# A change to a kernel

A Trainium2 kernel in Tile for eight cores. Each change is traced through the code before it is run; then its result is given, and at the end why.

## The inputs

From the reference program:

~~~python
kernel_name = 'mk_vit_tower_postln_d1_tok_img1024_r4_32d1c8'
~~~

The reference program's inputs, by name, type and shape, before any split over the cores:

~~~text
x: bfloat16 [16, 3, 96, 96]
L0_tok_ln1_w: bfloat16 [768]
L0_tok_W: bfloat16 [256, 768]
L0_tok_ln2_w: bfloat16 [256]
L0_attn_Wq: bfloat16 [2048, 256]
L0_attn_Wk: bfloat16 [2048, 256]
L0_attn_Wv: bfloat16 [2048, 256]
L0_attn_Wo: bfloat16 [256, 2048]
L0_attn_lambda_q1: bfloat16 [8, 128]
L0_attn_lambda_k1: bfloat16 [8, 128]
L0_attn_lambda_q2: bfloat16 [8, 128]
L0_attn_lambda_k2: bfloat16 [8, 128]
L0_attn_rms_scale: bfloat16 [256]
L0_ffn_Wg: bfloat16 [256, 8]
L0_ffn_W1: bfloat16 [8, 256, 352]
L0_ffn_W2: bfloat16 [8, 256, 352]
L0_ffn_W3: bfloat16 [8, 352, 256]
L0_ffn_Ws1: bfloat16 [256, 704]
L0_ffn_Ws2: bfloat16 [256, 704]
L0_ffn_Ws3: bfloat16 [704, 256]
~~~

## The kernel

This version passes the check below.

~~~python
import math
import ml_dtypes
import numpy as np
import concourse.tile as tile
from concourse import mybir
BF = mybir.dt.bfloat16
F32 = mybir.dt.float32
FH = mybir.dt.float16
ACT = mybir.ActivationFunctionType
ALU = mybir.AluOpType
AX = mybir.AxisListType
CORES = ("core_a", "core_b", "hbm")
G8 = [list(range(8))]
EPS = 1e-5
T = 72
LAMBDA_INIT = 0.8 - 0.6 * math.exp(-0.3)
SCALING = 1.0 / math.sqrt(128.0)
def input_shard_spec():
    return {
        "x": (CORES, None, None, None),
        "L0_tok_W": (CORES, None),
        "L0_attn_Wq": (CORES, None),
        "L0_attn_Wk": (CORES, None),
        "L0_attn_Wv": (CORES, None),
        "L0_attn_Wo": (None, CORES),
        "L0_attn_lambda_q1": (CORES, None),
        "L0_attn_lambda_k1": (CORES, None),
        "L0_attn_lambda_q2": (CORES, None),
        "L0_attn_lambda_k2": (CORES, None),
    }
def _posemb():
    dim = 256
    y, x = np.meshgrid(np.arange(6, dtype=np.float32), np.arange(6, dtype=np.float32), indexing="ij")
    omega = np.arange(dim // 4, dtype=np.float32) / np.float32(dim // 4 - 1)
    omega = (1.0 / np.float32(10000.0) ** omega).astype(np.float32)
    y = y.reshape(-1)[:, None] * omega[None, :]
    x = x.reshape(-1)[:, None] * omega[None, :]
    pe = np.concatenate([np.sin(x), np.cos(x), np.sin(y), np.cos(y)], axis=1).astype(np.float32)
    return np.concatenate([pe, pe], axis=0)
def _perm():
    m = np.zeros((128, 272), np.float32)
    m[:, 0:128] = np.eye(128)
    for b in range(2):
        for c in range(3):
            for i in range(6):
                for h in range(2):
                    m[((b * 3 + c) * 6 + i) * 2 + h, 128 + ((c * 2 + h) * 2 + b) * 6 + i] = 1.0
    for i in range(2):
        for q in range(36):
            m[64 * i + q, 200 + 36 * i + q] = 1.0
    return m.astype(ml_dtypes.bfloat16)
def kernel(tc: tile.TileContext, ins: dict, outs: list) -> None:
    nc = tc.nc
    out = outs[0]
    PE, V, S, P, SY = nc.tensor, nc.vector, nc.scalar, nc.gpsimd, nc.sync
    pe_d = nc.inline_tensor(_posemb(), name="posemb_tab")
    id_d = nc.inline_tensor(_perm(), name="ident_tab")
    ALLE = {mybir.EngineType.PE, mybir.EngineType.Activation, mybir.EngineType.DVE, mybir.EngineType.SP}
    with (
        tc.sbuf_pool(name="sb", bufs=1) as sb,
        tc.psum_pool(name="ps", bufs=5) as pp,
        tc.psum_pool(name="long", bufs=2) as lpool,
        tc.psum_pool(name="warm", bufs=1) as wp,
        tc.manual_schedule(engines=ALLE),
    ):
        def st(shape, dt, name):
            return sb.tile(shape, dt, name=name)
        def ps(shape, dt, name):
            return pp.tile(shape, dt, name=name, tag="bank")
        def psl(shape, dt, name):
            return lpool.tile(shape, dt, name=name, tag="lbank")
        xs = st([72, 8, 96], BF, "xs")
        SY.dma_start(out=xs[:], in_=ins["x"][:].flatten().rearrange("(q p w) -> q p w", q=72, p=8))
        idp = st([128, 272], BF, "idp")
        S.dma_start(out=idp[:], in_=id_d[:])
        idb = idp[:, 0:128]
        wn = st([32, 768], BF, "wn")
        SY.dma_start(out=wn[:], in_=ins["L0_tok_W"][:, :])
        vecs = st([6, 128], BF, "vecs")
        S.dma_start(out=vecs[:], in_=ins["L0_tok_ln1_w"].rearrange("(a b) -> a b", b=128))
        wqn = st([128, 2, 256], BF, "wqn")
        wkn = st([128, 2, 256], BF, "wkn")
        wvn = st([128, 2, 256], BF, "wvn")
        won = st([128, 2, 256], BF, "won")
        for w, k in ((wqn, "q"), (wkn, "k"), (wvn, "v"), (won, "o")):
            SY.dma_start(out=w[:], in_=ins["L0_attn_W" + k].rearrange("(c p) d -> p c d", p=128))
        vec2 = st([6, 128], BF, "vec2")
        P.dma_start(out=vec2[0:2, :], in_=ins["L0_attn_rms_scale"].rearrange("(a b) -> a b", b=128))
        g2 = st([T, 256], BF, "g2")
        pe = st([T, 256], F32, "pe")
        SY.dma_start(out=g2[:], in_=ins["L0_tok_ln2_w"][:].partition_broadcast(T))
        SY.dma_start(out=pe[:], in_=pe_d[:])
        for i, k in enumerate(("q1", "k1", "q2", "k2")):
            SY.dma_start(out=vec2[2 + i : 3 + i, :], in_=ins["L0_attn_lambda_" + k][:, :])
        wg = st([128, 2, 8], BF, "wg")
        SY.dma_start(out=wg[:], in_=ins["L0_ffn_Wg"].rearrange("(c p) d -> p c d", p=128))
        ws1 = st([128, 2, 704], BF, "ws1")
        ws2 = st([128, 2, 704], BF, "ws2")
        ws3 = st([128, 6, 256], BF, "ws3")
        w1 = st([128, 2, 8, 352], BF, "w1")
        w2 = st([128, 2, 8, 352], BF, "w2")
        w3 = st([128, 8, 3, 256], BF, "w3")
        def gate_loads(tile_ap):
            V.memset(tile_ap, 0.0)
        def load_shared():
            SY.dma_start(out=ws1[:], in_=ins["L0_ffn_Ws1"].rearrange("(c p) d -> p c d", p=128))
            SY.dma_start(out=ws2[:], in_=ins["L0_ffn_Ws2"].rearrange("(c p) d -> p c d", p=128))
        def load_up(w, key, e0, ne):
            for c in range(2):
                src = ins[key][e0 : e0 + ne, 128 * c : 128 * c + 128, :].rearrange("e p h -> p e h")
                SY.dma_start(out=w[:, c, e0 : e0 + ne, :], in_=src)
        def load_down(e0, ne):
            for k in range(2):
                src = ins["L0_ffn_W3"][e0 : e0 + ne, 128 * k : 128 * k + 128, :].rearrange("e p d -> p e d")
                SY.dma_start(out=w3[:, e0 : e0 + ne, k, :], in_=src)
            src = ins["L0_ffn_W3"][e0 : e0 + ne, 256:352, :].rearrange("e p d -> p e d")
            SY.dma_start(out=w3[0:96, e0 : e0 + ne, 2, :], in_=src)
        def load_shared_down():
            SY.dma_start(out=ws3[:, 0:5, :], in_=ins["L0_ffn_Ws3"][0:640, :].rearrange("(c p) d -> p c d", p=128))
            SY.dma_start(out=ws3[0:64, 5, :], in_=ins["L0_ffn_Ws3"][640:704, :])
        load_shared()
        junk = st([128, 512], BF, "junk")
        V.memset(junk[:], 1.0)
        ones = junk[:, 0:128]
        on32 = st([128, 128], F32, "on32")
        P.memset(on32[:], 1.0)
        S.preload_act_table_set("natural_log_exp_and_others")
        avg = st([128, 128], BF, "avg")
        V.memset(avg[:], 1.0 / 256)
        epc = st([128, 1], F32, "epc")
        V.memset(epc[:], EPS)
        ablk = [st([128, 8, T], FH, f"ablk{s}") for s in range(2)]
        P.memset(ablk[0][:], 0.0)
        V.memset(ablk[1][:], 0.0)
        wps = wp.tile([128, 512], F32, name="wps")
        def warm(n, cols=512):
            for _ in range(n):
                PE.matmul(wps[:, 0:cols], ones, junk[:, 0:cols], start=True, stop=True)
        warm(4)
        xr = st([72, 6, 8, 16], BF, "xr")
        V.tensor_copy(xr[:], xs[:].rearrange("q p (j w) -> q j p w", j=6))
        gv_ps = ps([128, 6], BF, "gv_ps")
        wt_ps = ps([128, 6, 32], BF, "wt_ps")
        for dc in range(6):
            PE.transpose(wt_ps[:, dc, :], wn[:, 128 * dc : 128 * dc + 128], idb[0:32, 0:32])
        PE.transpose(gv_ps[:], vecs[:], idb[0:6, 0:6])
        gv = st([128, 6], F32, "gv")
        V.tensor_scalar_mul(gv[:], gv_ps[:], -1.0)
        wm = st([128, 6, 32], FH, "wm")
        V.tensor_tensor(wm[:], wt_ps[:], gv[:].unsqueeze(2).to_broadcast([128, 6, 32]), ALU.mult)
        wa = st([128, 8, 6, 32], FH, "wa")
        with tc.collective(replica_groups=G8, shared_outs=[wa[:]], sems=1) as cc:
            inc = cc.remote_dma_broadcast_einops(wa[:], wm[:], remote_sem=cc.sems[0], repeat="R p c f -> S p R c f")
            cc.wait_inc(cc.sems[0], inc, acquire=[wa[:]])
        xt_ps = ps([128, 6, 12, 6], F32, "xt_ps")
        for j in range(6):
            PE.matmul(xt_ps[:, :, :, j], xr[:, j].rearrange("q p w -> q (p w)"), idp[0:72, 128:200], start=True, stop=True)
        xt = st([128, 6, T], BF, "xt")
        S.copy(xt[:], xt_ps[:].rearrange("p a b j -> p a (b j)"))
        warm(1)
        def wtrans_pe(src, nm):
            t_ps = ps([128, 2, 256], BF, nm + "_ps")
            for c in range(2):
                for ec in range(2):
                    PE.transpose(t_ps[:, c, 128 * ec : 128 * ec + 128], src[:, ec, 128 * c : 128 * c + 128], idb)
            return t_ps
        tq = wtrans_pe(wqn, "wqT")
        mu_ps = ps([128, T], F32, "mu_ps")
        for dc in range(6):
            PE.matmul(mu_ps[:], avg[:], xt[:, dc, :], start=dc == 0, stop=dc == 5)
        xc = st([128, 6, T], FH, "xc")
        xq = st([128, 6, T], BF, "xq")
        V.scalar_tensor_tensor(xc[:], mu_ps[:].unsqueeze(1).to_broadcast([128, 6, T]), 1.0 / 3, xt[:], ALU.mult, ALU.subtract)
        wqT = st([128, 2, 256], FH, "wqT")
        wkT = st([128, 2, 256], FH, "wkT")
        wvT = st([128, 2, 256], FH, "wvT")
        woT = st([128, 2, 256], FH, "woT")
        tk = wtrans_pe(wkn, "wkT")
        tv = wtrans_pe(wvn, "wvT")
        S.copy(wqT[:], tq[:])
        S.activation(xq[:], xc[:], ACT.Square)
        S.copy(wkT[:], tk[:])
        S.copy(wvT[:], tv[:])
        idh = st([128, 128], FH, "idh")
        V.tensor_copy(idh[:], idb)
        warm(3)
        z_ps = psl([T, 256], F32, "z_ps")
        for dc in range(6):
            PE.matmul(z_ps[:], xc[:, dc, :], wa[:, :, dc, :], start=dc == 0, stop=dc == 5)
        q_ps = psl([T, 1], F32, "q_ps")
        for dc in range(6):
            PE.matmul(q_ps[:], xq[:, dc, :], ones[:, 0:1], start=dc == 0, stop=dc == 5)
        epx = st([T, 1], F32, "epx")
        to = wtrans_pe(won, "woT")
        gw_ps = ps([128, 6], BF, "gw_ps")
        PE.transpose(gw_ps[:], vec2[:], idb[0:6, 0:6])
        rsc = st([128, 2], F32, "rsc")
        def ln_stats(src, eps_ap, nm):
            stt = st([T, 6], F32, nm + "_st")
            V.bn_stats(stt[:], src)
            if nm == "l2":
                V.tensor_scalar(epx[:], q_ps[:], EPS / 768, EPS * EPS, ALU.mult, ALU.add)
            mv = st([T, 2], F32, nm + "_mv")
            V.bn_aggr(mv[:], stt[:])
            lnv = st([T, 1], F32, nm + "_ln")
            S.activation(lnv[:], mv[:, 1:2], ACT.Ln, bias=eps_ap)
            r = st([T, 1], F32, nm + "_r")
            S.activation(r[:], lnv[:], ACT.Exp, scale=-0.5)
            return mv, r
        mv, r = ln_stats(z_ps[:], epx[:], "l2")
        zt = st([T, 256], F32, "zt")
        V.scalar_tensor_tensor(zt[:], z_ps[:], mv[:, 0:1], g2[:], ALU.subtract, ALU.mult)
        hb = st([T, 256], FH, "hb")
        V.scalar_tensor_tensor(hb[:], zt[:], r[:], pe[:], ALU.mult, ALU.add)
        lv = st([128, 6], F32, "lv")
        V.tensor_copy(lv[:], gw_ps[:])
        lp = st([128, 2], F32, "lp")
        V.tensor_tensor(lp[:], lv[:, 2::2], lv[:, 3::2], ALU.mult)
        V.tensor_scalar_mul(rsc[:], lv[:, 0:2], 1.0 - LAMBDA_INIT)
        warm(6)
        def gather_T(src, nm):
            t_ps = ps([128, 2, T], FH, nm + "_ps")
            for c in range(2):
                PE.transpose(t_ps[:, c, :], src[:, 128 * c : 128 * c + 128], idh[0:T, 0:T])
            mine = st([128, 2, T], FH, nm + "_mine")
            V.tensor_copy(mine[:], t_ps[:])
            al = st([128, 8, 2, T], FH, nm + "_all")
            with tc.collective(replica_groups=G8, shared_outs=[al[:]], sems=1) as cc:
                inc = cc.remote_dma_broadcast_einops(al[:], mine[:], remote_sem=cc.sems[0], repeat="R p c f -> S p R c f")
                cc.wait_inc(cc.sems[0], inc, acquire=[al[:]])
            return mine, al
        _, ha = gather_T(hb, "h")
        gate_loads(w1[0:1, 0, 0, 0:1])
        load_up(w1, "L0_ffn_W1", 0, 4)
        load_up(w1, "L0_ffn_W1", 4, 4)
        load_up(w2, "L0_ffn_W2", 0, 4)
        load_up(w2, "L0_ffn_W2", 4, 4)
        ls_ps = ps([128, 2], F32, "ls_ps")
        PE.matmul(ls_ps[:], on32[:], lp[:], start=True, stop=True)
        le = st([128, 2], F32, "le")
        for c in range(2):
            S.mul(woT[:, c, :], to[:, c, :], rsc[:, c : c + 1])
        S.activation(le[:], ls_ps[:], ACT.Exp)
        warm(3)
        m_ps = ps([128, 2, 256], F32, "m_ps")
        for c in range(2):
            for ec in range(2):
                PE.matmul(m_ps[:, c, :], wvn[:, ec, 128 * c : 128 * c + 128], woT[:, ec, :], start=ec == 0, stop=ec == 1)
        mm_ = st([128, 2, 256], FH, "mm")
        S.copy(mm_[:], m_ps[:])
        s_ps = [psl([128, 8, 36], F32, f"s{s}_ps") for s in range(2)]
        V.memset(s_ps[0][:], 0.0)
        V.memset(s_ps[1][:], 0.0)
        warm(2)
        nl = st([128, 1], F32, "nl")
        V.scalar_tensor_tensor(nl[:], le[:, 1:2], -LAMBDA_INIT, le[:, 0:1], ALU.add, ALU.subtract)
        den = st([128, 1], F32, "den")
        V.scalar_tensor_tensor(den[:], nl[:], -1.0, nl[:], ALU.mult, ALU.max)
        V.tensor_scalar(den[:], den[:], 1.0, None, ALU.add)
        il = st([128, 1], F32, "il")
        V.reciprocal(il[:], den[:])
        sel = [st([128, T], FH, f"sel{s}") for s in range(2)]
        V.tensor_scalar(sel[0][:], idp[:, 200:272], il[:], None, ALU.mult)
        V.tensor_scalar(sel[1][:], idp[:, 200:272], il[:], nl[:], ALU.mult, ALU.mult)
        leps = st([128, 1], F32, "leps")
        V.tensor_scalar(leps[:], il[:], il[:], EPS, ALU.mult, ALU.mult)
        qk = {n: st([128, 8, T], FH, n) for n in ("q0", "k0", "q1", "k1")}
        vT = st([128, 2, 8, T], FH, "vT")
        vw = st([T, 8, 256], FH, "vw")
        gm = st([T, 8, T], FH, "gm")
        def proj(n, hf, eng):
            sl = slice(4 * hf, 4 * hf + 4)
            w = {"q": wqT, "k": wkT, "v": wvT}[n[0]]
            sx = int(n[1])
            a_ps = ps([128, 4, T], F32, f"{n}_ps")
            for c in range(2):
                PE.matmul(a_ps[:], w[:, c, 128 * sx : 128 * sx + 128], ha[:, sl, c, :], start=c == 0, stop=c == 1)
            dst = vT[:, sx, sl, :] if n[0] == "v" else qk[n][:, sl, :]
            if eng is S:
                S.copy(dst, a_ps[:])
            else:
                eng.tensor_copy(dst, a_ps[:])
        def vw_bank(b):
            v_ps = ps([T, 2, 256], F32, "v_ps")
            for k in range(2):
                for c in range(2):
                    PE.matmul(v_ps[:, k, :], ha[:, 2 * b + k, c, :], mm_[:, c, :], start=c == 0, stop=c == 1)
            return v_ps
        def vw_evac(b, v_ps):
            S.copy(vw[:, 2 * b : 2 * b + 2, :], v_ps[:])
        def gram(hf, eng):
            g_ps = ps([T, 4, T], F32, "g_ps")
            for k in range(4):
                for ec in range(2):
                    PE.matmul(g_ps[:, k, :], vT[:, ec, 4 * hf + k, :], vT[:, ec, 4 * hf + k, :], start=ec == 0, stop=ec == 1)
            if eng is S:
                S.mul(gm[:, 4 * hf : 4 * hf + 4, :], g_ps[:], 1.0 / 256)
            else:
                eng.tensor_scalar_mul(gm[:, 4 * hf : 4 * hf + 4, :], g_ps[:], 1.0 / 256)
        mx = st([128, 2, 8], F32, "mx")
        dd = st([128, 2, 8, 36], F32, "dd")
        prob = st([128, 2, 8, 36], FH, "prob")
        sm = st([128, 2, 8], F32, "sm")
        rr = st([128, 2, 8], F32, "rr")
        A, B, AB = slice(0, 4), slice(4, 8), slice(0, 8)
        def scores(s):
            q, k = qk[f"q{s}"], qk[f"k{s}"]
            for R in range(8):
                for i in range(2):
                    PE.matmul(s_ps[s][64 * i : 64 * i + 36, R, :], q[:, R, 36 * i : 36 * i + 36], k[:, R, 36 * i : 36 * i + 36], start=True, stop=True)
        def smax(s, sl):
            V.reduce_max(mx[:, s, sl], s_ps[s][:, sl], axis=AX.X)
        def ssub(s, sl):
            n = sl.stop - sl.start
            V.tensor_tensor(dd[:, s, sl], s_ps[s][:, sl], mx[:, s, sl].unsqueeze(2).to_broadcast([128, n, 36]), ALU.subtract)
        def ex(s, sl):
            S.activation(prob[:, s, sl], dd[:, s, sl], ACT.Exp, scale=SCALING)
        def ssum(s, sl):
            V.reduce_sum(sm[:, s, sl], prob[:, s, sl], axis=AX.X)
        def norm(s, sl, eng):
            n = sl.stop - sl.start
            for i in range(2):
                eng.tensor_tensor(
                    ablk[s][64 * i : 64 * i + 36, sl, 36 * i : 36 * i + 36],
                    prob[64 * i : 64 * i + 36, s, sl],
                    rr[64 * i : 64 * i + 36, s, sl].unsqueeze(2).to_broadcast([36, n, 36]),
                    ALU.mult,
                )
        proj("q0", 0, S)
        proj("k0", 0, V)
        proj("q0", 1, S)
        proj("k0", 1, V)
        proj("q1", 0, S)
        proj("k1", 0, V)
        scores(0)
        smax(0, AB)
        proj("q1", 1, S)
        proj("k1", 1, S)
        ssub(0, AB)
        ex(0, AB)
        proj("v0", 0, S)
        scores(1)
        proj("v1", 0, S)
        smax(1, A)
        smax(1, B)
        ssub(1, A)
        ssub(1, B)
        ssum(0, AB)
        V.reciprocal(rr[:, 0], sm[:, 0])
        norm(0, AB, P)
        proj("v0", 1, S)
        ex(1, A)
        ex(1, B)
        proj("v1", 1, S)
        gram(0, S)
        gram(1, S)
        ssum(1, A)
        ssum(1, B)
        V.reciprocal(rr[:, 1], sm[:, 1])
        norm(1, A, V)
        norm(1, B, V)
        v_ps = [vw_bank(b) for b in range(4)]
        for b in range(4):
            vw_evac(b, v_ps[b])
        at = st([T, 8, T], FH, "at")
        at_ps = [ps([T, 4, T], F32, f"at_ps{hf}") for hf in range(2)]
        ga_ps = [psl([T, 4, T], F32, f"ga_ps{hf}") for hf in range(2)]
        pr = st([T, 8, T], FH, "pr")
        y_ps = [None] * 4
        def at_mm(hf):
            for k in range(4):
                for s in range(2):
                    PE.matmul(at_ps[hf][:, k, :], ablk[s][:, 4 * hf + k, :], sel[s][:], start=s == 0, stop=s == 1)
        def ga_mm(hf):
            for k in range(4):
                R = 4 * hf + k
                PE.matmul(ga_ps[hf][:, k, :], gm[:, R, :], at[:, R, :], start=True, stop=True)
        def y_bank(b):
            y_ps[b] = ps([T, 2, 256], F32, "y_ps")
            for k in range(2):
                PE.matmul(y_ps[b][:, k, :], at[:, 2 * b + k, :], vw[:, 2 * b + k, :], start=True, stop=True)
        at_mm(0)
        V.tensor_copy(at[:, A], at_ps[0][:])
        at_mm(1)
        ga_mm(0)
        S.copy(at[:, B], at_ps[1][:])
        V.tensor_tensor(pr[:, A], at[:, A], ga_ps[0][:], ALU.mult)
        y_bank(0)
        ga_mm(1)
        V.tensor_tensor(pr[:, B], at[:, B], ga_ps[1][:], ALU.mult)
        y_bank(1)
        y_bank(2)
        ss_ps = ps([T, 8], F32, "ss_ps")
        for R in range(8):
            PE.matmul(ss_ps[:, R : R + 1], pr[:, R, :], ones[0:T, 0:1], start=True, stop=True)
        y_bank(3)
        ssc = st([T, 8], F32, "ssc")
        V.tensor_scalar(ssc[:], ss_ps[:], 0.0, None, ALU.max)
        lnr = st([T, 8], F32, "lnr")
        S.activation(lnr[:], ssc[:], ACT.Ln, bias=leps[0:T])
        ri = st([T, 8], F32, "ri")
        S.activation(ri[:], lnr[:], ACT.Exp, scale=-0.5)
        ysend = st([T, 8, 256], FH, "ysend")
        V.tensor_tensor(ysend[:, 0:2, :], y_ps[0][:], ri[:, 0:2].unsqueeze(2).to_broadcast([T, 2, 256]), ALU.mult)
        for k in range(2):
            S.mul(ysend[:, 2 + k, :], y_ps[1][:, k, :], ri[:, 2 + k : 3 + k])
        V.tensor_tensor(ysend[:, 4:6, :], y_ps[2][:], ri[:, 4:6].unsqueeze(2).to_broadcast([T, 2, 256]), ALU.mult)
        S.mul(ysend[:, 6, :], y_ps[3][:, 0, :], ri[:, 6:7])
        V.tensor_scalar(ysend[:, 7, :], y_ps[3][:, 1, :], ri[:, 7:8], None, ALU.mult)
        gate_loads(w3[0:1, 0, 0, 0:1])
        gate_loads(ws3[0:1, 0, 0:1])
        load_shared_down()
        load_down(0, 8)
        yr = st([T, 8, 256], FH, "yr")
        with tc.collective(replica_groups=G8, shared_outs=[yr[:]], sems=1) as cc:
            inc = cc.remote_dma_broadcast_einops(yr[:], ysend[:], remote_sem=cc.sems[0], rearrange="R p S f -> S p R f")
            cc.wait_inc(cc.sems[0], inc, acquire=[yr[:]])
        a_ps = ps([T, 256], F32, "acc_ps")
        PE.matmul(a_ps[:], idh[0:T, 0:T], hb[:], start=True, stop=False)
        warm(7)
        for R in range(8):
            PE.matmul(a_ps[:], idh[0:T, 0:T], yr[:, R, :], start=False, stop=R == 7)
        mv2, r2 = ln_stats(a_ps[:], epc[0:T], "lm")
        S.preload_act_table_set("silu_and_others")
        h2b = st([T, 256], FH, "h2b")
        V.tensor_scalar(h2b[:], a_ps[:], mv2[:, 0:1], r2[:], ALU.subtract, ALU.mult)
        warm(7)
        ht_ps = ps([128, 2, T], FH, "ht_ps")
        for c in range(2):
            PE.transpose(ht_ps[:, c, :], h2b[:, 128 * c : 128 * c + 128], idh[0:T, 0:T])
        h2m = st([128, 2, T], FH, "h2m")
        V.tensor_copy(h2m[:], ht_ps[:])
        lg_ps = ps([T, 8], F32, "lg_ps")
        for c in range(2):
            PE.matmul(lg_ps[:], h2m[:, c, :], wg[:, c, :], start=c == 0, stop=c == 1)
        def shared_chunk(m):
            n = 128 if m < 5 else 64
            sl = slice(128 * m, 128 * m + n)
            return (lambda c: ws1[:, c, sl]), (lambda c: ws2[:, c, sl]), None, (lambda d: ws3[0:n, m, 128 * d : 128 * d + 128]), n
        def expert_chunk(e, k):
            n = 128 if k < 2 else 96
            sl = slice(128 * k, 128 * k + n)
            return (lambda c: w1[:, c, e, sl]), (lambda c: w2[:, c, e, sl]), e, (lambda d: w3[0:n, e, k, 128 * d : 128 * d + 128]), n
        groups = [
            [shared_chunk(m) for m in range(5)],
            [shared_chunk(5)],
            [expert_chunk(e, k) for e in range(0, 3) for k in range(2)],
            [expert_chunk(e, 2) for e in range(0, 4)],
            [expert_chunk(e, k) for e in range(3, 6) for k in range(2)],
            [expert_chunk(e, k) for e in range(6, 8) for k in range(2)],
            [expert_chunk(e, 2) for e in range(4, 8)],
        ]
        NG = len(groups)
        sg = [st([128, len(g), T], BF, f"sg{i}") for i, g in enumerate(groups)]
        hid = [st([128, len(g), T], BF, f"hid{i}") for i, g in enumerate(groups)]
        h2g = st([128, 8, 2, T], FH, "h2g")
        fT = [psl([128, T], F32, f"fT{d}") for d in range(2)]
        def up_g(i):
            g, n = groups[i], groups[i][0][4]
            g_ps = ps([128, len(g), T], F32, f"g_ps{i}")
            for k, ch in enumerate(g):
                for c in range(2):
                    PE.matmul(g_ps[0:n, k, :], ch[0](c), h2m[:, c, :], start=c == 0, stop=c == 1)
            S.activation(sg[i][0:n], g_ps[0:n], ACT.Silu)
        def up_u(i):
            g, n = groups[i], groups[i][0][4]
            u_ps = ps([128, len(g), T], F32, f"u_ps{i}")
            for k, ch in enumerate(g):
                for c in range(2):
                    rhs = h2m[:, c, :] if ch[2] is None else h2g[:, ch[2], c, :]
                    PE.matmul(u_ps[0:n, k, :], ch[1](c), rhs, start=c == 0, stop=c == 1)
            V.tensor_tensor(hid[i][0:n], sg[i][0:n], u_ps[0:n], ALU.mult)
        def down(i):
            g, n = groups[i], groups[i][0][4]
            for k, ch in enumerate(g):
                for d in range(2):
                    PE.matmul(fT[d][:], ch[3](d), hid[i][0:n, k, :], start=i == 0 and k == 0, stop=i == NG - 1 and k == len(g) - 1)
        up_g(0)
        up_g(1)
        top = st([T, 8], F32, "top")
        V.max(top[:], lg_ps[:])
        nb = st([T, 1], F32, "nb")
        V.tensor_scalar(nb[:], top[:, 0:1], top[:, 1:2], -0.5, ALU.add, ALU.mult)
        msk = st([T, 8], F32, "msk")
        V.tensor_scalar(msk[:], lg_ps[:], top[:, 1:2], 0.5, ALU.is_ge, ALU.mult)
        th = st([T, 8], F32, "th")
        S.activation(th[:], lg_ps[:], ACT.Tanh, bias=nb[:])
        gw = st([T, 8], FH, "gw")
        V.scalar_tensor_tensor(gw[:], th[:], 1.0, msk[:], ALU.add, ALU.mult)
        up_u(0)
        up_u(1)
        up_g(2)
        up_g(3)
        for hf in range(2):
            wb_ps = ps([128, 4, T], F32, "wb_ps")
            for k in range(4):
                e = 4 * hf + k
                PE.matmul(wb_ps[:, k, :], gw[:, e : e + 1].to_broadcast([T, 128]), idh[0:T, 0:T], start=True, stop=True)
            V.tensor_tensor(
                h2g[:, 4 * hf : 4 * hf + 4, :, :],
                h2m[:].unsqueeze(1).to_broadcast([128, 4, 2, T]),
                wb_ps[:].unsqueeze(2).to_broadcast([128, 4, 2, T]),
                ALU.mult,
            )
        up_g(4)
        down(0)
        down(1)
        up_g(5)
        up_g(6)
        S.preload_act_table_set("natural_log_exp_and_others")
        up_u(2)
        up_u(3)
        up_u(4)
        down(2)
        up_u(5)
        down(3)
        up_u(6)
        for i in range(4, NG):
            down(i)
        fts = st([128, 2, T], BF, "fts")
        S.copy(fts[:, 0, :], fT[0][:])
        V.tensor_copy(fts[:, 1, :], fT[1][:])
        f_ps = ps([T, 256], F32, "fin_ps")
        for d in range(2):
            PE.matmul(f_ps[:, 128 * d : 128 * d + 128], idh[0:T, 0:T], h2b[:, 128 * d : 128 * d + 128], start=True, stop=False)
            PE.matmul(f_ps[:, 128 * d : 128 * d + 128], fts[:, d, :], idb, start=False, stop=True)
        mv3, r3 = ln_stats(f_ps[:], epc[0:T], "lf")
        o = st([T, 256], BF, "o")
        V.tensor_scalar(o[:], f_ps[:], mv3[:, 0:1], r3[:], ALU.subtract, ALU.mult)
        oa = st([T, 8, 256], BF, "oa")
        with tc.collective(replica_groups=G8, shared_outs=[oa[:]], sems=1) as cc:
            inc = cc.remote_dma_broadcast_einops(oa[:], o[:], remote_sem=cc.sems[0], repeat="R p f -> S p R f")
            cc.wait_inc(cc.sems[0], inc, acquire=[oa[:]])
        SY.dma_start(out=out.rearrange("(r b) t d -> (b t) r d", r=8), in_=oa[:])
~~~

## The check

Each version is built for the chip and then run in the instruction-level simulator with its race detector on. The run must end, and the outputs must be finite and agree with the reference within bounds. A version can fail by a data race, a semaphore race, a deadlock, NaN or inf, wrong values, a read of memory that it has not written, or a refusal by the build. The simulator fills memory that was never written with NaN and refuses most reads of bytes that still belong to an earlier tile. Tile gives a tile its slot at its first write; tiles of one tag take their slots in the order in which the code first writes them, while other ready work may be reordered; a deadlock over slots is found when the kernel is built.

## Change 1, to the kernel above

~~~diff
--- before.py
+++ after.py
@@ -137,17 +137,14 @@
             for _ in range(n):
                 PE.matmul(wps[:, 0:cols], ones, junk[:, 0:cols], start=True, stop=True)
         warm(4)
+        warm(1, 320)
         xr = st([72, 6, 8, 16], BF, "xr")
         V.tensor_copy(xr[:], xs[:].rearrange("q p (j w) -> q j p w", j=6))
-        gv_ps = ps([128, 6], BF, "gv_ps")
         wt_ps = ps([128, 6, 32], BF, "wt_ps")
         for dc in range(6):
             PE.transpose(wt_ps[:, dc, :], wn[:, 128 * dc : 128 * dc + 128], idb[0:32, 0:32])
-        PE.transpose(gv_ps[:], vecs[:], idb[0:6, 0:6])
-        gv = st([128, 6], F32, "gv")
-        V.tensor_scalar_mul(gv[:], gv_ps[:], -1.0)
         wm = st([128, 6, 32], FH, "wm")
-        V.tensor_tensor(wm[:], wt_ps[:], gv[:].unsqueeze(2).to_broadcast([128, 6, 32]), ALU.mult)
+        S.copy(wm[:], wt_ps[:])
         wa = st([128, 8, 6, 32], FH, "wa")
         with tc.collective(replica_groups=G8, shared_outs=[wa[:]], sems=1) as cc:
             inc = cc.remote_dma_broadcast_einops(wa[:], wm[:], remote_sem=cc.sems[0], repeat="R p c f -> S p R c f")
@@ -155,6 +152,10 @@
         xt_ps = ps([128, 6, 12, 6], F32, "xt_ps")
         for j in range(6):
             PE.matmul(xt_ps[:, :, :, j], xr[:, j].rearrange("q p w -> q (p w)"), idp[0:72, 128:200], start=True, stop=True)
+        gv_ps = ps([128, 6], BF, "gv_ps")
+        PE.transpose(gv_ps[:], vecs[:], idb[0:6, 0:6])
+        gv = st([128, 6], F32, "gv")
+        V.tensor_scalar_mul(gv[:], gv_ps[:], -1.0)
         xt = st([128, 6, T], BF, "xt")
         S.copy(xt[:], xt_ps[:].rearrange("p a b j -> p a (b j)"))
         warm(1)
@@ -171,6 +172,10 @@
         xc = st([128, 6, T], FH, "xc")
         xq = st([128, 6, T], BF, "xq")
         V.scalar_tensor_tensor(xc[:], mu_ps[:].unsqueeze(1).to_broadcast([128, 6, T]), 1.0 / 3, xt[:], ALU.mult, ALU.subtract)
+        xg = st([128, 6, T], FH, "xg")
+        for k in range(2):
+            S.mul(xg[:, k, :], xc[:, k, :], gv[:, k : k + 1])
+        V.tensor_tensor(xg[:, 2:6, :], xc[:, 2:6, :], gv[:, 2:6].unsqueeze(2).to_broadcast([128, 4, T]), ALU.mult)
         wqT = st([128, 2, 256], FH, "wqT")
         wkT = st([128, 2, 256], FH, "wkT")
         wvT = st([128, 2, 256], FH, "wvT")
@@ -183,10 +188,10 @@
         S.copy(wvT[:], tv[:])
         idh = st([128, 128], FH, "idh")
         V.tensor_copy(idh[:], idb)
-        warm(3)
+        warm(2)
         z_ps = psl([T, 256], F32, "z_ps")
         for dc in range(6):
-            PE.matmul(z_ps[:], xc[:, dc, :], wa[:, :, dc, :], start=dc == 0, stop=dc == 5)
+            PE.matmul(z_ps[:], xg[:, dc, :], wa[:, :, dc, :], start=dc == 0, stop=dc == 5)
         q_ps = psl([T, 1], F32, "q_ps")
         for dc in range(6):
             PE.matmul(q_ps[:], xq[:, dc, :], ones[:, 0:1], start=dc == 0, stop=dc == 5)
@@ -217,7 +222,7 @@
         lp = st([128, 2], F32, "lp")
         V.tensor_tensor(lp[:], lv[:, 2::2], lv[:, 3::2], ALU.mult)
         V.tensor_scalar_mul(rsc[:], lv[:, 0:2], 1.0 - LAMBDA_INIT)
-        warm(6)
+        warm(5)
         def gather_T(src, nm):
             t_ps = ps([128, 2, T], FH, nm + "_ps")
             for c in range(2):
@@ -352,16 +357,16 @@
         ex(1, A)
         ex(1, B)
         proj("v1", 1, S)
+        v_ps = [vw_bank(0), vw_bank(1)]
         gram(0, S)
         gram(1, S)
+        for b in range(2):
+            vw_evac(b, v_ps[b])
         ssum(1, A)
         ssum(1, B)
         V.reciprocal(rr[:, 1], sm[:, 1])
         norm(1, A, V)
         norm(1, B, V)
-        v_ps = [vw_bank(b) for b in range(4)]
-        for b in range(4):
-            vw_evac(b, v_ps[b])
         at = st([T, 8, T], FH, "at")
         at_ps = [ps([T, 4, T], F32, f"at_ps{hf}") for hf in range(2)]
         ga_ps = [psl([T, 4, T], F32, f"ga_ps{hf}") for hf in range(2)]
@@ -379,52 +384,61 @@
             y_ps[b] = ps([T, 2, 256], F32, "y_ps")
             for k in range(2):
                 PE.matmul(y_ps[b][:, k, :], at[:, 2 * b + k, :], vw[:, 2 * b + k, :], start=True, stop=True)
+        v_ps += [vw_bank(2)]
         at_mm(0)
         V.tensor_copy(at[:, A], at_ps[0][:])
         at_mm(1)
+        S.copy(at[:, B], at_ps[1][:])
         ga_mm(0)
-        S.copy(at[:, B], at_ps[1][:])
+        v_ps += [vw_bank(3)]
+        vw_evac(2, v_ps[2])
         V.tensor_tensor(pr[:, A], at[:, A], ga_ps[0][:], ALU.mult)
+        ga_mm(1)
         y_bank(0)
-        ga_mm(1)
         V.tensor_tensor(pr[:, B], at[:, B], ga_ps[1][:], ALU.mult)
         y_bank(1)
-        y_bank(2)
+        vw_evac(3, v_ps[3])
         ss_ps = ps([T, 8], F32, "ss_ps")
         for R in range(8):
             PE.matmul(ss_ps[:, R : R + 1], pr[:, R, :], ones[0:T, 0:1], start=True, stop=True)
+        y_bank(2)
         y_bank(3)
+        ysend = st([T, 8, 257], FH, "ysend")
+        V.tensor_copy(ysend[:, 0:2, 0:256], y_ps[0][:])
         ssc = st([T, 8], F32, "ssc")
         V.tensor_scalar(ssc[:], ss_ps[:], 0.0, None, ALU.max)
         lnr = st([T, 8], F32, "lnr")
         S.activation(lnr[:], ssc[:], ACT.Ln, bias=leps[0:T])
-        ri = st([T, 8], F32, "ri")
-        S.activation(ri[:], lnr[:], ACT.Exp, scale=-0.5)
-        ysend = st([T, 8, 256], FH, "ysend")
-        V.tensor_tensor(ysend[:, 0:2, :], y_ps[0][:], ri[:, 0:2].unsqueeze(2).to_broadcast([T, 2, 256]), ALU.mult)
-        for k in range(2):
-            S.mul(ysend[:, 2 + k, :], y_ps[1][:, k, :], ri[:, 2 + k : 3 + k])
-        V.tensor_tensor(ysend[:, 4:6, :], y_ps[2][:], ri[:, 4:6].unsqueeze(2).to_broadcast([T, 2, 256]), ALU.mult)
-        S.mul(ysend[:, 6, :], y_ps[3][:, 0, :], ri[:, 6:7])
-        V.tensor_scalar(ysend[:, 7, :], y_ps[3][:, 1, :], ri[:, 7:8], None, ALU.mult)
+        S.copy(ysend[:, 2:4, 0:256], y_ps[1][:])
+        S.activation(ysend[:, :, 256:257].rearrange("t r f -> t (r f)"), lnr[:], ACT.Exp, scale=-0.5)
+        V.tensor_copy(ysend[:, 4:6, 0:256], y_ps[2][:])
+        S.copy(ysend[:, 6:8, 0:256], y_ps[3][:])
         gate_loads(w3[0:1, 0, 0, 0:1])
         gate_loads(ws3[0:1, 0, 0:1])
         load_shared_down()
         load_down(0, 8)
-        yr = st([T, 8, 256], FH, "yr")
+        yr = st([T, 8, 257], FH, "yr")
         with tc.collective(replica_groups=G8, shared_outs=[yr[:]], sems=1) as cc:
             inc = cc.remote_dma_broadcast_einops(yr[:], ysend[:], remote_sem=cc.sems[0], rearrange="R p S f -> S p R f")
             cc.wait_inc(cc.sems[0], inc, acquire=[yr[:]])
         a_ps = ps([T, 256], F32, "acc_ps")
         PE.matmul(a_ps[:], idh[0:T, 0:T], hb[:], start=True, stop=False)
-        warm(7)
+        warm(8)
+        dg = st([T, 8, T], FH, "dg")
+        for sl in (A, B):
+            V.tensor_tensor(
+                dg[:, sl],
+                idh[0:T, 0:T].unsqueeze(1).to_broadcast([T, 4, T]),
+                yr[:, sl, 256:257].to_broadcast([T, 4, T]),
+                ALU.mult,
+            )
         for R in range(8):
-            PE.matmul(a_ps[:], idh[0:T, 0:T], yr[:, R, :], start=False, stop=R == 7)
+            PE.matmul(a_ps[:], dg[:, R, :], yr[:, R, 0:256], start=False, stop=R == 7)
         mv2, r2 = ln_stats(a_ps[:], epc[0:T], "lm")
         S.preload_act_table_set("silu_and_others")
         h2b = st([T, 256], FH, "h2b")
         V.tensor_scalar(h2b[:], a_ps[:], mv2[:, 0:1], r2[:], ALU.subtract, ALU.mult)
-        warm(7)
+        warm(6)
         ht_ps = ps([128, 2, T], FH, "ht_ps")
         for c in range(2):
             PE.transpose(ht_ps[:, c, :], h2b[:, 128 * c : 128 * c + 128], idh[0:T, 0:T])
~~~

### Trace

1. The hunks in order.
 - Front: `warm(1, 320)` is added. `wm` becomes a plain `S.copy` of `wt_ps`. `gv_ps`/`gv` move behind the `xt_ps` matmuls. A new `xg` [128,6,72] FH is made from `xc` and `gv`, and `z_ps` reads `xg`. The warm counts change.
 - Attention: `vw_bank(0)`, `vw_bank(1)` move before the grams. Banks 2 and 3 are interleaved with `at_mm` and `ga_mm`. Evacuations move with them. Tags touched are "bank" (5 slots) and "lbank" (2 slots).
 - Send: `ysend`/`yr` widen to 257 and `ri` goes into column 256. Copies replace the scaled evacuations.
 - Receive: `dg` [72,8,72] FH is built from `idh` and `yr` column 256. The accumulation uses `dg[:, R, :]` and `yr[:, R, 0:256]`.

2. Algebra at the front. The old z was the sum over d of xc·(W·(−g)), with `xc` = mean − x. The new one is the sum of (xc·(−g))·W. `wm` holds W only and `xg` holds xc·gv, so the product matches. `q_ps` still reads `xq`, the square of the unscaled `xc`. Does `xg` cover all six chunks? k = 0, 1 go through `S.mul(xg[:, k, :], ...)` and 2:6 through the V instruction. All six are written before the z matmuls.

3. Operands at the front. `S.copy(wm[:], wt_ps[:])` reads bf16 PSUM on ScalarE and writes SBUF. The Trainium skill's PSUM page allows reads of any dtype at element alignment. `gv[:, k : k + 1]` is an F32 [128,1] scale, written by V before `xc` on the same in-order stream, and Tile adds the wait for S. The V product takes two SBUF inputs, both starting at partition 0.

4. Do the front slots close? First writes in "bank" are wt, xt, gv, tq, mu (five), then tk, tv, to, gw. tk needs a free slot, and wt is freed by `S.copy(wm...)`, which depends on wt transposes only. tv needs another, and xt is freed by `S.copy(xt...)`. S then holds at `S.mul(xg...)`, which waits for V's `xc` and so for mu on PE. mu precedes tk in PE order, so PE is not waiting on S there. to can take gv's slot, which V frees early. gw can take mu's, freed by `xc`. No cycle forms.

5. Attention slots, run by hand. PE order is v11 projection, vw0, vw1, gram0, gram1, vw2, at0, at1, (ga0), vw3, (ga1), y0, y1, ss, y2, y3. S order is copy of v11, gram0, gram1, evac0, evac1, at B copy, evac2, evac3, Ln.
 - By gram1 the five newest tiles are v11, vw0, vw1, g0, g1. Gram0 already needs v11's copy for `vT`, so nothing waits backwards.
 - vw2 takes v11's slot. at0 and at1 take g0's and g1's slots, which S frees without needing later PE work.
 - vw3 takes vw0 or vw1, freed by evac0 and evac1.
 - y0 can take the other of these, y1 at0's slot (V copies it right after `at_mm(0)`), ss at1's or vw2's.
 - y3 makes y0, y1, ss, y2, y3 live: exactly five. It needs vw3 gone. evac3 waits only on vw3, at1 and earlier S work, all before y0 on PE. That closes.

6. "lbank": ga0 and ga1 follow the two score tiles. Those are released by `smax`/`ssub` on V, before `norm` and hence before `at_mm`. `fT` later takes these slots after the `pr` products.

7. Are moved reads behind their writes? y0 reads `vw` 0:2 (evac0), y1 2:4 (evac1). y2 is traced after both `vw_evac(2...)` and `vw_evac(3...)`, and so is y3. `ga_mm(1)` reads `at[:, B]`, whose S copy is traced before it. `mm_` and `ha` exist well before vw0. Each dependency is traced in the right direction.

8. Queue circularity at the tail. V: at A copy, pr A, pr B, copy y0, ssc, copy y2. S: evac3, Ln (waits ssc), copy y1, Exp, copy y3. PE finishes y3 with no wait on V's or S's y copies, because five slots hold them all. `acc_ps` comes later and needs one free; all free up. No loop.

9. `ysend` coverage. Columns 0:256 are written for 0:2, 2:4, 4:6, 6:8, and column 256 for all eight by the Exp. So all 8·257 elements over 72 partitions are written before the send. Is the output pattern legal? `ysend[:, :, 256:257].rearrange("t r f -> t (r f)")` has steps 257 and 1 with f of size 1, which is one stride-257 dimension of 8. Whether the rearranger merges over a size-1 dimension is builder behaviour not printed. Mathematically it is representable, and ScalarE writes SBUF at 2-byte alignment (514R + 512 bytes). A small risk remains.

10. The transfer. Each destination gets a 514-byte row per partition. Source and receiver shapes are both [72,8,257], so the einops string still fits. Offsets 514R are multiples of 2, which is the stated start rule for fp16. Semaphore use is unchanged: one sem, `inc` computed by the call.

11. The receive side. `yr[:, sl, 256:257]` is [72,4,1] broadcast to [72,4,72], and `idh[0:T, 0:T].unsqueeze(1)` gives the same shape. V is now a first reader of `yr`. Is it ordered with the arrival? `cc.wait_inc(cc.sems[0], inc, acquire=[yr[:]])` acquires the tile, and Tile tracks V's read like PE's. dg[j,i] is ri[j] for i = j, else 0, so dg.T @ yr gives ri[i]·y[i]. The sender's `ri[t, S]` travels with block S, which is the block it normalises. Off-diagonals are 0 times a finite number.

12. Numbers. Raw y in fp16 was formerly y·ri in fp16. y is an attention average of projected values, far below 65504. `ri` is at most about 316/il, and il = 1/den with den = 1 + |nl|, of order a few, so it fits fp16. Rounding `ri` adds a 2^-11 relative error, under the bf16 noise of the output.

13. Accumulation. `a_ps` is opened with start=True on `hb`, and `warm(8)` writes the other pool's bank, so no bits in it are cleared. R = 7 stops it. SBUF growth is about 864 + 1152 + 32 bytes against large slack.

14. Weighing. No cycle, missing write or wrong factor turned up. The riskiest new access is V's read of `yr` column 256, closed by the `acquire=[yr[:]]` line. After it come the size-1 rearrange and fifth-slot y3, the latter closed by evac3 depending only on earlier PE work. The forecast is a pass.

Verdict before the run: it passes the check (chance of passing: 86 in 100).

### Result

The version passed the check.

## Why change 1 passed

A near version read memory that it had not written, or went out of bounds:

~~~text
concourse.bass_interp.WorkerFailure: Worker process crashed during simulation: 1 (exit code 1), 2 (exit code 1), 3 (exit code 1), 4 (exit code 1), 7 (exit code 1)
Worker 1 raised RuntimeError: Attempt to read data for sbuf tensor ysend_546 (id: 77) accessed memory that's partially uninitialized
(The other workers' errors are in this exception's `raised`, and on stderr.)
~~~

From that version to this one:

~~~diff
--- before.py
+++ after.py
@@ -404,5 +404,5 @@
         y_bank(2)
         y_bank(3)
-        ysend = st([T, 8, 258], FH, "ysend")
+        ysend = st([T, 8, 257], FH, "ysend")
         V.tensor_copy(ysend[:, 0:2, 0:256], y_ps[0][:])
         ssc = st([T, 8], F32, "ssc")
@@ -418,5 +418,5 @@
         load_shared_down()
         load_down(0, 8)
-        yr = st([T, 8, 258], FH, "yr")
+        yr = st([T, 8, 257], FH, "yr")
         with tc.collective(replica_groups=G8, shared_outs=[yr[:]], sems=1) as cc:
             inc = cc.remote_dma_broadcast_einops(yr[:], ysend[:], remote_sem=cc.sems[0], rearrange="R p S f -> S p R f")
~~~

The riskiest place is the widened send buffer. The push sends all of `ysend[:]`, so every element must have been written first.

In this version `ysend = st([T, 8, 257], FH, "ysend")` has 257 columns. Four copies fill columns 0:256 for blocks 0:2, 2:4, 4:6 and 6:8. `S.activation(ysend[:, :, 256:257]...)` fills column 256 for all eight. That is 8·257 = 2056 elements on each of 72 partitions, with none left over.

The near version had 258 columns and the same writers. Column 257, 8 elements per partition, had no writer. The message names it: a read of `sbuf tensor ysend_546` met memory that is "partially uninitialized". The reader is likely the push. The rule that memory must be written before it is read comes from the check and the message.

`yr` narrows to 257 with the source, so the pattern `R p S f -> S p R f` still matches. On arrival, V reads column 256 to build `dg`. The `acquire=[yr[:]]` makes this core's later reads of `yr` wait for the count, V's included, although `cc.wait_inc` itself holds no engine.

The scale factor travels with its own block, and `dg[:, R, :]` applies it in the matmul, so the values hold too.

On a chip. No chip run of this version is shown, and a pass in the simulator leaves that open.

The trace in hindsight. The forecast was right. Step 9 decided it: it counted the written columns against the sent width, and step 11 closed the arrival with `acquire=[yr[:]]`.

Step 5 is false in "Gram0 already needs v11's copy for `vT`". `gram(0, S)` reads `vT` blocks 0 to 3, written by `proj("v0", 0, S)` and `proj("v1", 0, S)`. It is `gram(1, S)`, reading blocks 4 to 7, that needs the copy of `proj("v1", 1, S)`. The slot conclusion stands, since those copies precede the gram evacuations on S.

The pass settles step 9's doubt about the size-1 rearrange in the build. Step 12's "of order a few" and its range for raw y were guesses about inputs that are not printed; the pass shows only that the outputs agreed for the check's inputs.

To carry over. When a value is packed into extra columns of a tile that is sent whole, count the columns that the writers fill against the declared width, and check that the receiving tile keeps the same shape.
